# A change to a kernel

A Trainium2 kernel in raw Bass. Each change is traced through the code before it is run; then its result is given, and at the end why.

## The inputs

From the reference program:

~~~python
kernel_name = 'mk_macaron_d1_jaxref_r4_82ab8d'
~~~

The reference program's inputs, by name, type and shape:

~~~text
L0_attn_x: float32 [8, 1024, 256]
L0_attn_w_qkv: float32 [768, 256]
L0_attn_w_gated: float32 [256, 256]
L0_attn_w_proj: float32 [256, 256]
L0_attn_gn_weight: float32 [256]
L0_attn_gn_bias: float32 [256]
L0_ffn_router_w: float32 [256, 8]
L0_ffn_w1: float32 [8, 256, 1024]
L0_ffn_w2: float32 [8, 1024, 256]
L0_ffn_bias: float32 [1, 1, 256]
~~~

## The kernel

This version passes the check below. Parts that the changes do not touch are left out, as marked.

~~~python
import numpy as np
import concourse.bass as bass
from concourse import mybir
from contextlib import ExitStack
DT = mybir.dt
ALU = mybir.AluOpType
ACT = mybir.ActivationFunctionType
AX = mybir.AxisListType
P = 128
B, T, C = 8, 1024, 256
N = B * T
NT = T // P
KC = C // P
H, D = 16, 16
HH = H // KC
HB = P // 2
E, TOPK, FF = 8, 2, 1024
# ... lines 18 to 35 left out
        at += n
    return out, at
# ... lines 38 to 48 stand in the diff
        m = bank_of(kind, b, j)
        nth[m][kind, b, j] = len(nth[m]) + 1 + (B * NT if m == 0 else 0)
    for b in range(-1, B):
        for kind, shift, j in BANK_FILLS:
# ... lines 53 to 55 left out
    for kind, shift, j in DRAIN_FILLS:
        fill(kind, B + shift, j)
    return nth
def macaron_kernel(nc, x_in, w_qkv, w_gated, w_proj, gn_w, gn_b, router_w, w1, w2, f_bias,
# ... lines 60 to 62 left out
    with ctx:
        def sb(name, shape, dt=fp32, mem=ctx):
            return mem.enter_context(nc.sbuf_tensor(name, shape, dt))
        def sems(prefix, names):
# ... lines 67 to 72 stand in the diff
        K_ = {n: cst[:, a:b] for n, (a, b) in at.items()}
        ident, before, causal, headmean = (K_[n] for n in ("ident", "before", "causal", "headmean"))
# ... lines 75 to 97 stand in the diff
        pos = sb("pos", [P, TOPK, NT, E])
        base = sb("base", [P, TOPK, E])
        rank0 = sb("rank0", [P, TOPK, E])
        red = sb("red", [P, 4, NT])
# ... lines 102 to 107 left out
        with ExitStack() as mem:
# ... lines 109 to 122 left out
            wraw = sb("wraw", [P, 10, C], fp32, mem)
        rope = sb("rope", [P, NT, 2, 2 * C])
        xnh, xnl = sb("xnh", [P, KC, T], f32r), sb("xnl", [P, KC, T], f32r)
        qk = sb("qk", [P, 2, 2 * C])
        qkT = sb("qkT", [P, 2, 2 * KC, P])
        qm = sb("qm", [P, 2, KC, 2, P])
# ... lines 129 to 135 stand in the diff
        ygh, ygl = sb("ygh", [P, KC, T], f32r), sb("ygl", [P, KC, T], f32r)
        banks = ctx.enter_context(nc.psum_tensor("bank", [P, 8, 512], fp32))
        bank = [banks[:, i, :] for i in range(8)]
        nth = fill_numbers()
# ... lines 140 to 155 stand in the diff
        def tile_sum(j, t, end):
            if end:
                return bank[2 + 2 * (j % 2) + t][:, 0:C]
# ... lines 159 to 163 left out
        def _(sp):
# ... lines 165 to 259 left out
            def front_load(b):
                if b >= 1:
                    sp.wait_ge(A.xn, b * NT)
                sp.dma_start(xb[:], acc1_t[b, :, :, :]).then_inc(A.x, 16)
            def residual_load(b):
                if b == B - 1:
# ... lines 266 to 278 stand in the diff
                sp.dma_start(rope[:, t, :, :], rope_in[t, :, :, :]).then_inc(S0.rope, 16)
            front_load(1)
            for b in range(B):
                if b >= 2:
                    residual_store(b - 2)
# ... lines 284 to 292 stand in the diff
            residual_store(B - 1)
            ffn(1)
            sp.wait_ge(F[1].add, NG * GT * 16)
        @block.gpsimd
        def _(pool):
# ... lines 298 to 312 left out
            def half_bias(b, j):
                if not 0 <= b < B:
# ... lines 315 to 322 stand in the diff
            for b in range(B):
# ... lines 324 to 416 left out
            def residual_power(b):
                if 0 <= b < B:
                    power(R[1], lnr, b)
# ... lines 420 to 444 left out
            def drain():
# ... lines 446 to 454 stand in the diff
                half_bias(B - 2, 3)
# ... lines 456 to 461 left out
        def _(pe):
# ... lines 463 to 591 left out
            pe.wait_ge(R[0].sm_r, 2 * B + 1)
            pe.wait_ge(S0.wraw, 48)
            for n in range(20):
                j, k = n // KC, n % KC
# ... lines 596 to 602 stand in the diff
                m = bank_of(kind, b, j)
                if nth[m][kind, b, j] > 1:
                    pe.wait_ge(frees[m], nth[m][kind, b, j] - 1)
                return bank[m], fulls[m]
            def split_product(out, x_h, x_l, w_h, w_l, weights_left=False):
                n = 0
                for k in range(KC):
                    for x, w in ((x_h, w_h), (x_h, w_l), (x_l, w_h)):
                        a, c = (w, x) if weights_left else (x, w)
                        last = pe.matmul(out, a(k), c(k), start=(n == 0), stop=(n == 3 * KC - 1))
                        n += 1
                return last
            def w_parts(first, n):
                return (lambda k: wTh[:, k, first:first + n]), (lambda k: wTl[:, k, first:first + n])
            def x_parts(first, n):
                return (lambda k: xnh[:, k, first:first + n]), (lambda k: xnl[:, k, first:first + n])
# ... lines 619 to 627 left out
            def project(n):
# ... lines 629 to 634 left out
                split_product(bank[0][:], *x_parts(i * P, P), *w_parts(W_QK, 2 * C)).then_inc(A.qk, 1)
            def project_values(n):
                if not 0 <= n < B * NT:
                    return
# ... lines 639 to 645 stand in the diff
                m, half = j % 2, j // 2
                pe.wait_ge(A.t_r, nth[2]["front", b, 2 * half + 1])
                o, full = claim("gate", b, j)
                split_product(o[:], *x_parts(half * 512, 512), *w_parts(W_G + m * P, P), True).then_inc(full, 1)
            def turn(n):
# ... lines 651 to 653 left out
                o, full = claim("turn", n // NT, n % NT)
# ... lines 655 to 715 left out
            def head_means(b):
# ... lines 717 to 719 left out
                o, full = claim("means", b, 0)
                pe.matmul(o[:, 0:KC], headmean, gmv[:, :, 0], start=True, stop=True).then_inc(full, 1)
            def head_variances(b):
                if not 0 <= b < B:
                    return
# ... lines 725 to 781 stand in the diff
                pe.wait_ge(R[1].link, b * LINKS + SCAN_LINK)
                o, full = claim("counts", b, 0)
# ... lines 784 to 786 left out
            def sequence(b):
# ... lines 788 to 792 left out
                turn(n + 1)
                memory(n)
# ... lines 795 to 813 stand in the diff
                new_state(n + 2, 1)
# ... lines 815 to 824 left out
                turn(n + 4)
                memory(n + 3)
                new_state(n + 3, 1)
# ... lines 828 to 838 stand in the diff
                new_state(n + 4, 1)
                gate(b, 2)
                new_state(n + 5, 0)
                project(n + 7)
                memory(n + 4)
# ... lines 844 to 867 stand in the diff
                new_state(n + 7, 0)
                project_values(n + 8)
                attend(n + 6)
# ... lines 871 to 901 stand in the diff
            for n in range(WARM):
                pe.transpose(bank[7][:, 0:P], ident, ident)
# ... lines 904 to 909 left out
            pe.wait_ge(A.v_r, len(nth[1]))
            pe.wait_ge(A.t_r, len(nth[2]))
            ffn(1)
        @block.scalar
# ... lines 914 to 922 stand in the diff
                if b >= 1:
                    if j == NT // 2 - 1:
                        act.wait_ge(R[0].sm, b)
# ... lines 926 to 928 left out
            for b in range(B):
                act.wait_ge(R[0].lnnm, b + 1)
                act.wait_ge(R[0].half, b + 1)
                for j in range(NT // 2):
                    for t in range(2 * j, 2 * j + 2):
                        normalise(R[0], ln0[b], xa[:, b, t, :], xa[:, b], t)
# ... lines 935 to 947 stand in the diff
                    for k in range(KC):
                        act.wait_ge(f.xT, xT_value + k)
                        act.activation(xh[j % 2][:, k, :], bank[6 + k][:], ACT.Copy).then_inc(f.xh, 1)
# ... lines 951 to 1007 left out
            def filled(kind, b, j):
                m = bank_of(kind, b, j)
                act.wait_ge(fulls[m], nth[m][kind, b, j])
                return bank[m], frees[m]
# ... lines 1012 to 1018 left out
            def front_evac(b, j):
                if not 0 <= b < B:
                    return
                o, free = filled("front", b, j)
                act.activation(xnh[:, :, 2 * j * P:(2 * j + 2) * P].rearrange("p k (t x) -> p t k x", t=2),
                               o[:].rearrange("p (t k x) -> p t k x", t=2, k=KC), ACT.Copy).then_inc(A.f, 1)
            def values(n):
                if not 0 <= n < B * NT:
                    return
                o, free = filled("values", n // NT, n % NT)
                if n >= 2:
# ... lines 1030 to 1036 stand in the diff
                o, free = filled("turn", n // NT, n % NT)
                if n >= 2:
                    act.wait_ge(A.y, n - 1)
                full = o[:].rearrange("p (m x) -> p m x", x=P)
# ... lines 1041 to 1076 left out
            def last_head_norm(j):
# ... lines 1078 to 1082 left out
                for k in range(KC):
                    act.activation(by_tile(yg[:, k, :])[:, 2 * j:2 * j + 2, :], spaced(yT[:, k, :])[:, 2 * j:2 * j + 2, :], ACT.Identity,
                                   bias=gsm[:, 6, k:k + 1], scale=gsm[:, 4, k:k + 1]).then_inc(A.yg, 1)
# ... lines 1086 to 1089 left out
            def residual_norm(b, j):
                if not 0 <= b < B:
                    return
                if j == 0:
                    act.wait_ge(R[1].lnnm, b + 1)
# ... lines 1095 to 1114 stand in the diff
                values(n + 1)
# ... lines 1116 to 1127 stand in the diff
                values(n + 3)
# ... lines 1129 to 1154 left out
                front_evac(b + 1, 2)
# ... lines 1156 to 1194 stand in the diff
            ffn(1)
        @block.vector
        def _(dve):
            def tile_stats(S, ln, x, t):
                dve.bn_stats(ln.st[:, t, :], x[:, t, :]).then_inc(S.lnst, 1)
# ... lines 1200 to 1211 left out
            def norm_shift(S, ln, b):
                dve.wait_ge(S.lnrs, b + 1)
                dve.scalar_tensor_tensor(ln.nm[:], ln.mv[:, 0], -0.5, ln.rs[:], ALU.mult, ALU.mult).then_inc(S.lnnm, 1)
# ... lines 1215 to 1220 left out
                def did(ins):
                    ins.then_inc(S.link, 1)
                    n[0] += 1
# ... lines 1224 to 1227 left out
            def choice_steps(r, b):
                S = R[r]
# ... lines 1230 to 1241 left out
            def second_steps(r, b):
                S = R[r]
# ... lines 1244 to 1253 left out
            def first_choices(b):
                S = R[0]
# ... lines 1256 to 1266 left out
            def residual_choices(b):
                if not 0 <= b < B:
# ... lines 1269 to 1285 stand in the diff
            def places(b, part):
                if not 0 <= b < B:
                    return
                S = R[1]
# ... lines 1290 to 1329 left out
            def first_places(b):
                S = R[0]
# ... lines 1332 to 1363 left out
            def slot_entries(r, b):
                if not 0 <= b < B:
                    return
                S = R[r]
                did, after, n = steps(S, b, PLACE_LINK)
                after(PLACE_LINK)
                did(dve.tensor_scalar(sel[:, 4, :], sel[:, 3, :], float(CAP), None, ALU.is_le))
                did(dve.tensor_tensor(sel[:, 5, :], sel[:, 3, :], sel[:, 0, :], ALU.subtract))
                after(PLACE_LINK + 1)
                did(dve.tensor_scalar(sel[:, 6, :], sel[:, 4, :], -BIG, BIG + SLOTS - 1.0, ALU.mult, ALU.add))
                did(dve.scalar_tensor_tensor(pay[:, b, :, 1], sel[:, 2, :], 0.5, sel[:, 4, :], ALU.mult, ALU.mult))
                after(PLACE_LINK + 4)
                dve.tensor_tensor(idx[:, b], sel[:, 5, :], sel[:, 6, :], ALU.add).then_inc(S.pay, 1)
                dve.wait_ge(S.pay, b + 1)
                assert n[0] == LINKS
            def start_route(r):
                dve.memset(base[:], 0.0).then_inc(S0.base, 1)
                if r == 0:
# ... lines 1382 to 1388 stand in the diff
                dve.wait_ge(X0[b], 16)
                for t in range(NT):
                    tile_stats(R[0], ln0[b], xa[:, b], t)
# ... lines 1392 to 1407 left out
            for b in range(B):
# ... lines 1409 to 1413 left out
                slot_entries(0, b)
# ... lines 1415 to 1423 stand in the diff
                    for k in range(KC):
                        dve.wait_ge(f.xh, xh_value + k)
                        dve.tensor_tensor(xl[j % 2][:, k, :], bank[6 + k][:], xh[j % 2][:, k, :].bitcast(fp32), ALU.subtract).then_inc(f.xl, 1)
# ... lines 1427 to 1469 left out
            def front_stats(b, j):
# ... lines 1471 to 1474 left out
                for t in range(2 * j, 2 * j + 2):
                    tile_stats(A, lnf, xb, t)
            def front_variance(b):
# ... lines 1478 to 1485 stand in the diff
                dve.wait_ge(A.f, b * (NT // 2) + j + 1)
                s = slice(2 * j * P, (2 * j + 2) * P)
                wide_k = lambda a: a.rearrange("p k (t x) -> p t k x", t=2)
                dve.tensor_tensor(wide_k(xnl[:, :, s]), bank[2][:].rearrange("p (t k x) -> p t k x", t=2, k=KC), wide_k(xnh[:, :, s].bitcast(fp32)),
                                  ALU.subtract).then_inc(A.t_r, 1)
# ... lines 1491 to 1512 left out
            def carry(n, blk):
                if not 0 <= n < B * NT:
                    return
                dve.wait_ge(A.st, 2 * n + blk + 1)
                if n >= 3:
                    dve.wait_ge(A.y, n - 2)
                dve.tensor_tensor(state[:, (2 * n + blk) % 8, :, :], bank[7][:, 0:KC * 32].rearrange("p (k x) -> p k x", k=KC),
                                  K_["pairmask"].unsqueeze(1).to_broadcast([P, KC, 32]), ALU.mult).then_inc(A.st_r, 1)
# ... lines 1521 to 1593 left out
            def last_low(j):
                s = slice(2 * j * P, (2 * j + 2) * P)
                dve.wait_ge(A.ygh, (B - 1) * KC + j + 1)
                dve.tensor_tensor(ygl[:, :, s], yg[:, :, s], ygh[:, :, s].bitcast(fp32), ALU.subtract).then_inc(A.ygl, 1)
            def residual(b, j):
                if not 0 <= b < B:
# ... lines 1600 to 1619 stand in the diff
            def residual_shift(b):
# ... lines 1621 to 1634 stand in the diff
                rotate(n + 2)
                carry(n + 1, 0)
# ... lines 1637 to 1644 left out
                carry(n + 2, 0)
# ... lines 1646 to 1652 stand in the diff
                places(b - 2, 0)
# ... lines 1654 to 1663 left out
                rotate(n + 5)
# ... lines 1665 to 1675 stand in the diff
                places(b - 2, 3)
# ... lines 1677 to 1752 stand in the diff
            for b in range(-1, B):
# ... lines 1754 to 1769 stand in the diff
ROW = 16
# ... lines 1771 to 1791 left out
    half = np.arange(0, D, 2, dtype=np.float32)
# ... lines 1793 to 1796 left out
    scale = vec[None, :] ** ((t.astype(np.float64) - T // 2) / 512.0)[:, None]
# ... lines 1798 to 1822 left out
~~~

## The check

Each version is built for the chip and then run in the instruction-level simulator with its race detector on. The run must end, and the outputs must be finite and agree with the reference within bounds. A version can fail by a data race, a semaphore race, a deadlock, NaN or inf, wrong values, a read of memory that it has not written, or a refusal by the build. The simulator fills memory that was never written with NaN and refuses most reads of bytes that still belong to an earlier tile.

## Change 1, to the kernel above

~~~diff
--- before.py
+++ after.py
@@ -38,11 +38,11 @@
 class Names(dict):
     __getattr__ = dict.__getitem__
 def bank_of(kind, b, j):
-    if kind == "gate" or kind in ("out", "residual") and b == B - 1:
+    if kind == "gate" or kind == "out" and b == B - 1:
         return 1 + j % 2
-    if kind in ("logits", "back", "counts") and b >= B - 2:
+    if kind == "counts" and b >= B - 2:
         return 0
-    return 2 if kind in ("turn", "front", "residual") else 1
+    return 2 if kind in ("turn", "front") or kind == "out" and j == 1 else 1
 def fill_numbers():
     nth = {0: {}, 1: {}, 2: {}}
     def fill(kind, b, j):
@@ -67,6 +67,7 @@
             return Names({n: ctx.enter_context(nc.semaphore(f"{prefix}_{n}")) for n in names.split()})
         acc1 = nc.dram_tensor("acc1", [ROWS, C], fp32).ap()
         xn_d = nc.dram_tensor("xn_rows", [ROWS, C], fp32).ap()
+        part_d = nc.dram_tensor("logit_parts", [N, E], fp32).ap()
         slot_d = [nc.dram_tensor(f"slot_table{r}", [SLOTS, ROW], fp32).ap() for r in range(2)]
         at, ncol = const_at()
         cst = sb("cst", [P, ncol])
@@ -75,23 +76,25 @@
         ones = sb("ones", [P, P])
         hbias = sb("hbias", [P, C])
         gnw, gnb = sb("gnw", [P, KC]), sb("gnb", [P, KC])
-        rw, rwide = sb("rw", [P, KC, E]), sb("rwide", [P, KC, 32])
-        wTh, wTl = sb("wTh", [P, KC, 5 * C], f32r), sb("wTl", [P, KC, 5 * C], f32r)
-        W_QK, W_V, W_G, W_P = 0, 2 * C, 3 * C, 4 * C
+        rw, rwc = sb("rw", [P, KC, E]), sb("rwc", [P, KC, E])
+        wTh, wTl = sb("wTh", [P, KC, 5 * C + 2 * E], f32r), sb("wTl", [P, KC, 5 * C + 2 * E], f32r)
+        W_QK, W_V, W_G, W_P = 0, 2 * C, 3 * C + E, 4 * C + E
+        W_VR, W_PR = W_V + C, W_P + C
         zrow = sb("zrow", [P, GT, C])
-        xb = sb("xb", [P, NT, C])
-        xr = sb("xr", [P, NT, C])
+        xb_wide, xr_wide = sb("xb", [P, NT, C + E]), sb("xr", [P, NT, C + E])
+        xb, xr = (a[:].rearrange("p t c -> p (t c)")[:, 0:NT * C].rearrange("p (t c) -> p t c", c=C) for a in (xb_wide, xr_wide))
         xn_r = sb("xn_r", [P, NT, C])
+        part, spread = sb("part", [P, 2, NT, E]), sb("spread", [P, 2, NT])
         xrT = sb("xrT", [P, NT, KC, P])
         vz = sb("vz", [P, 2, H * 2 * D])
         def stats(n, mem=ctx):
             return Names(st=sb(n + "_st", [P, NT, 6], fp32, mem), mv=sb(n + "_mv", [P, 5, NT], fp32, mem),
                          rv=sb(n + "_rv", [P, NT], fp32, mem), rs=sb(n + "_rs", [P, NT], fp32, mem), nm=sb(n + "_nm", [P, NT], fp32, mem))
-        rows_of = lambda b: xb if b == B - 1 else xr
+        rows_of = lambda b: xb_wide if b == B - 1 else xr_wide
         lnf, lnr = stats("lnf"), stats("lnr")
         gst, gmv = sb("gst", [P, KC, NT, 6]), sb("gmv", [P, KC, 2])
         gsm, gdv = sb("gsm", [P, 8, KC]), sb("gdv", [P, KC, 2 * NT])
-        dl, ex, d2 = (sb(n, [P, NT, E]) for n in ("dl", "ex", "d2"))
+        dl, ex, d2, dls = (sb(n, [P, NT, E]) for n in ("dl", "ex", "d2", "dls"))
         key = sb("key", [P, TOPK, NT, E])
         oh = sb("oh", [P, TOPK, NT, E])
         cnt, scn = sb("cnt", [P, TOPK, E, NT]), sb("scn", [P, TOPK, E, NT])
@@ -129,7 +132,6 @@
         aw = sb("aw", [P, 2, 2, 2, KC, 2, HB])
         rt1, rt2 = sb("rt1", [P, 2, 2 * C]), sb("rt2", [P, 2, 2 * C])
         state = sb("state", [P, 8, KC, 32])
-        lg = sb("lg", [P, 2 * P])
         xn_f = sb("xn_f", [P, 4, C])
         gT, yT, yg = sb("gT", [P, KC, T]), sb("yT", [P, KC, T]), sb("yg", [P, KC, T])
         y0 = sb("y0", [P, KC, P])
@@ -140,16 +142,18 @@
         S0 = sems("setup", "const vec hvec rw zero acc_z out_z xn_z slot0 slot1 rope wraw wT wTh wTl bias memset base passed")
         X0 = [ctx.enter_context(nc.semaphore(f"first_x{b}")) for b in range(B)]
         RN = "lnst lnmv lnrv lnrs lnnm xn xnst exp link pay scat scat1 stored half "
-        R = [sems(f"route{r}", RN + ("trp xT xT_r sm sm_r cnt stored1 stored2", "x x_last")[r]) for r in range(2)]
+        R = [sems(f"route{r}", RN + ("trp xT xT_r sm sm_r cnt stored1 stored2", "x x_last scaled")[r]) for r in range(2)]
         F = [sems(f"ffn{r}", "w1raw w2raw w1h w1l w2h w2l tab0 tab1 tab2 tab3 rows0 rows1 rows2 rows3 xe0 xe1 xT xh xl up gelu hh hl down y add")
              for r in range(2)]
-        A = sems("attn", "x lnst lnmv lnrv lnrs lnnm xn qk qk_r v v_r t t_r roped sc aw y y_r st st_r f "
+        A = sems("attn", "part x lnst lnmv lnrv lnrs lnnm xn qk qk_r v v_r t t_r roped sc aw y y_r st st_r f "
                          "gst gst2 gmv gs_r glink grs gaff yg moved gated ygh ygl")
         block = ctx.enter_context(nc.Block())
+        col_of = lambda j: j * P + (E if j * P >= 3 * C else 0)
         tok = lambda a: a[0:N, :].rearrange("(b t p) c -> b p t c", t=NT, p=P)
         acc1_t = tok(acc1)
         wide = lambda a: a[0:N, :].rearrange("(b p t) c -> b p t c", t=NT, p=P)
         x_w, acc1_w, xn_w, out_w = wide(x_in), wide(acc1), wide(xn_d), wide(out)
+        part_t, part_w = tok(part_d), wide(part_d)
         spare = lambda a: a[N:ROWS, :].rearrange("(t p) c -> p t c", p=P)
         spaced = lambda a: a.rearrange("p (q t) -> p t q", t=NT)
         by_tile = lambda a: a.rearrange("p (t q) -> p t q", t=NT)
@@ -266,13 +270,21 @@
                     sp.wait_ge(A.xn, B * NT)
                 elif b >= 1:
                     sp.wait_ge(R[1].stored, b * 16)
-                sp.dma_start(rows_of(b)[:], acc1_w[b, :, :, :]).then_inc(R[1].x_last if b == B - 1 else R[1].x, 16)
+                sp.dma_start(rows_of(b)[:, :, 0:C], acc1_w[b, :, :, :]).then_inc(R[1].x_last if b == B - 1 else R[1].x, 16)
+            def part_store(b):
+                sp.wait_ge(A.v_r, nth[1]["values", b, NT - 1])
+                sp.dma_start(part_t[b, :, :, :], part[:, b % 2]).then_inc(A.part, 16)
+            def part_load(b):
+                sp.wait_ge(A.part, b * 16 + 16)
+                if b >= 1:
+                    sp.wait_ge(R[1].link, (b - 1) * LINKS + EXP_LINK)
+                sp.dma_start(rows_of(b)[:, :, C:C + E], part_w[b, :, :, :]).then_inc(R[1].x_last if b == B - 1 else R[1].x, 16)
             def residual_store(b):
                 sp.wait_ge(R[1].xn, b * NT + NT)
                 sp.dma_start(xn_w[b, :, :, :], xn_r[:]).then_inc(R[1].xnst, 16)
             def output_store(b):
                 sp.wait_ge(R[1].half, (b + 1) * (NT // 2))
-                sp.dma_start(out_w[b, :, :, :], rows_of(b)[:]).then_inc(R[1].stored, 16)
+                sp.dma_start(out_w[b, :, :, :], rows_of(b)[:, :, 0:C]).then_inc(R[1].stored, 16)
             sp.wait_ge(F[0].add, NG * GT * 16)
             front_load(0)
             for t in range(NT):
@@ -284,9 +296,13 @@
                     output_store(b - 2)
                 if b >= 1:
                     residual_load(b - 1)
+                    part_store(b - 1)
+                    part_load(b - 1)
                 if b + 2 < B:
                     front_load(b + 2)
             residual_load(B - 1)
+            part_store(B - 1)
+            part_load(B - 1)
             residual_store(B - 2)
             sp.wait_ge(A.y, B * NT)
             ffn_weights(1)
@@ -315,8 +331,8 @@
                     return
                 pool.wait_ge(R[1].xn, b * NT + 2 * j + 2)
                 two = slice(2 * j, 2 * j + 2)
-                x = rows_of(b)
-                pool.tensor_tensor(x[:, two, :], x[:, two, :], hbias[:].unsqueeze(1).to_broadcast([P, 2, C]), ALU.add).then_inc(R[1].half, 1)
+                x = rows_of(b)[:, two, 0:C]
+                pool.tensor_tensor(x, x, hbias[:].unsqueeze(1).to_broadcast([P, 2, C]), ALU.add).then_inc(R[1].half, 1)
             for b in range(3):
                 power(R[0], ln0[b], b)
             pool.wait_ge(S0.slot0, 16)
@@ -446,9 +462,9 @@
                 head_power(B - 1)
                 for j in range(1, NT // 2):
                     slots(B - 3, j)
-                residual_power(B - 1)
                 for j in range(NT // 2):
                     slots(B - 2, j)
+                residual_power(B - 1)
                 for j in range(NT // 2):
                     slots(B - 1, j)
                 half_bias(B - 2, 2)
@@ -596,7 +612,16 @@
                 if n >= 4:
                     pe.wait_ge(S0.wTl, n - 3)
                 pe.transpose(bank[n % 4][:, 0:P], wraw[:, j, k * P:(k + 1) * P], ident).then_inc(S0.wT, 1)
-            pe.wait_ge(S0.wTl, 20)
+            for k in range(KC):
+                last = pe.matmul(bank[4][:, 0:E], ones[:], rw[:, k, :], start=(k == 0), stop=(k == KC - 1))
+            last.then_inc(S0.wT, 1)
+            pe.wait_ge(S0.bias, 2)
+            for k in range(KC):
+                for j in range(KC):
+                    last = pe.matmul(bank[5][:, k * E:(k + 1) * E], wraw[:, 8 + j, k * P:(k + 1) * P], rwc[:, j, :],
+                                     start=(j == 0), stop=(j == KC - 1))
+            last.then_inc(S0.wT, 1)
+            pe.wait_ge(S0.wTl, 22)
             ffn(0)
             fulls, frees = {0: A.qk, 1: A.v, 2: A.t}, {0: A.qk_r, 1: A.v_r, 2: A.t_r}
             def claim(kind, b, j):
@@ -639,7 +664,7 @@
                 b, i = n // NT, n % NT
                 pe.wait_ge(A.t_r, nth[2]["front", b, i // 2])
                 o, full = claim("values", b, i)
-                split_product(o[:, 0:C], *x_parts(i * P, P), *w_parts(W_V, C)).then_inc(full, 1)
+                split_product(o[:, 0:C + E], *x_parts(i * P, P), *w_parts(W_V, C + E)).then_inc(full, 1)
             def gate(b, j):
                 if not 0 <= b < B:
                     return
@@ -725,57 +750,13 @@
                 pe.wait_ge(A.gs_r, b + 1)
                 o, full = claim("variances", b, 0)
                 pe.matmul(o[:, 0:KC], headmean, gsm[:, 1, :], start=True, stop=True).then_inc(full, 1)
-            def out_pair(b, j):
-                if not 0 <= b < B:
-                    return
-                pe.wait_ge(A.ygl, b * KC + (j + 1 if b == B - 1 else KC))
+            def out_tile(b, j):
+                if not 0 <= b < B:
+                    return
+                pe.wait_ge(A.ygl, b * KC + (j // 2 + 1 if b == B - 1 else KC))
                 o, full = claim("out", b, j)
-                for t in range(2):
-                    s = slice((2 * j + t) * P, (2 * j + t + 1) * P)
-                    last = split_product(o[:, t * C:(t + 1) * C], lambda k: ygh[:, k, s], lambda k: ygl[:, k, s], *w_parts(W_P, C))
-                last.then_inc(full, 1)
-            def residual_pair(b, j):
-                if not 0 <= b < B:
-                    return
-                pe.wait_ge(R[1].xn, b * NT + 2 * j + 2)
-                o, full = claim("residual", b, j)
-                for t in range(2):
-                    for k in range(KC):
-                        last = pe.transpose(o[:, (t * KC + k) * P:(t * KC + k + 1) * P], xn_r[:, 2 * j + t, k * P:(k + 1) * P], ident)
-                last.then_inc(full, 1)
-            def logits(b):
-                if not 0 <= b < B:
-                    return
-                for j in (NT // 2 - 2, NT // 2 - 1):
-                    m = bank_of("residual", b, j)
-                    pe.wait_ge(frees[m], nth[m]["residual", b, j])
-                if b == 0:
-                    pe.wait_ge(S0.base, 6)
-                o, full = claim("logits", b, 0)
-                for k in range(KC):
-                    for g in range(4):
-                        last = pe.matmul(o[g * 32:(g + 1) * 32, 0:2 * P], rwide[:, k, :], xrT[:, 2 * g:2 * g + 2, k, :],
-                                         start=(k == 0), stop=(k == KC - 1), skip_group_check=True)
-                last.then_inc(full, 1)
-            def last_logits():
-                z = B - 1
-                o, full = claim("logits", z, 0)
-                for gs in (range(3), range(3, 4)):
-                    for g in gs:
-                        m = bank_of("residual", z, g)
-                        pe.wait_ge(frees[m], nth[m]["residual", z, g])
-                    for k in range(KC):
-                        for g in gs:
-                            last = pe.matmul(o[g * 32:(g + 1) * 32, 0:2 * P], rwide[:, k, :], xrT[:, 2 * g:2 * g + 2, k, :],
-                                             start=(k == 0), stop=(k == KC - 1), skip_group_check=True)
-                last.then_inc(full, 1)
-            def logits_back(b):
-                if not 0 <= b < B:
-                    return
-                o, full = claim("back", b, 0)
-                for j in range(2):
-                    last = pe.transpose(o[:, j * P:(j + 1) * P], lg[:, j * P:(j + 1) * P], ident)
-                last.then_inc(full, 1)
+                s = slice(j * P, (j + 1) * P)
+                split_product(o[:, 0:C + E], lambda k: ygh[:, k, s], lambda k: ygl[:, k, s], *w_parts(W_P, C + E)).then_inc(full, 1)
             def counts(b):
                 if not 0 <= b < B:
                     return
@@ -795,19 +776,15 @@
                 new_state(n + 1, 0)
                 head_means(b - 1)
                 attend(n)
-                residual_pair(b - 2, 2)
                 scores(n + 1, 0)
                 new_state(n + 1, 1)
                 head_variances(b - 1)
-                residual_pair(b - 2, 3)
                 project(n + 3)
                 project_values(n + 2)
                 turn(n + 2)
                 scores(n + 1, 1)
                 new_state(n + 2, 0)
-                logits(b - 2)
                 memory(n + 1)
-                logits_back(b - 2)
                 scores(n + 2, 0)
                 project(n + 4)
                 attend(n + 1)
@@ -828,11 +805,12 @@
                 scores(n + 3, 1)
                 project_values(n + 4)
                 gate(b, 1)
-                out_pair(b - 1, 0)
+                out_tile(b - 1, 0)
                 scores(n + 4, 0)
                 attend(n + 3)
                 new_state(n + 4, 0)
                 scores(n + 4, 1)
+                out_tile(b - 1, 1)
                 project(n + 6)
                 project_values(n + 5)
                 turn(n + 5)
@@ -844,24 +822,26 @@
                 front_pair(b + 1, 0)
                 new_state(n + 5, 1)
                 attend(n + 4)
+                out_tile(b - 1, 2)
                 scores(n + 5, 0)
-                out_pair(b - 1, 1)
+                out_tile(b - 1, 3)
                 turn(n + 6)
                 memory(n + 5)
                 scores(n + 5, 1)
                 project_values(n + 6)
                 gate(b, 3)
-                out_pair(b - 1, 2)
+                out_tile(b - 1, 4)
                 attend(n + 5)
                 front_pair(b + 1, 1)
                 project_values(n + 7)
                 new_state(n + 6, 0)
                 scores(n + 6, 0)
-                out_pair(b - 1, 3)
+                out_tile(b - 1, 5)
                 turn(n + 7)
                 new_state(n + 6, 1)
                 scores(n + 6, 1)
                 project(n + 8)
+                out_tile(b - 1, 6)
                 front_pair(b + 1, 2)
                 memory(n + 6)
                 scores(n + 7, 0)
@@ -871,31 +851,20 @@
                 new_state(n + 7, 1)
                 turn(n + 8)
                 scores(n + 7, 1)
+                out_tile(b - 1, 7)
                 new_state(n + 8, 0)
                 project(n + 9)
                 front_pair(b + 1, 3)
                 memory(n + 7)
                 attend(n + 7)
-                residual_pair(b - 1, 0)
                 new_state(n + 8, 1)
-                residual_pair(b - 1, 1)
             def drain():
                 a, z = B - 2, B - 1
                 head_means(z)
-                residual_pair(a, 2)
                 head_variances(z)
-                residual_pair(a, 3)
-                logits(a)
-                logits_back(a)
-                for j in range(NT // 2):
-                    out_pair(z, j)
-                residual_pair(z, 0)
-                residual_pair(z, 1)
                 counts(a)
-                residual_pair(z, 2)
-                residual_pair(z, 3)
-                last_logits()
-                logits_back(z)
+                for j in range(NT):
+                    out_tile(z, j)
                 counts(z)
             pe.wait_ge(F[0].y, NG * GT)
             pe.wait_ge(A.x, 16)
@@ -914,9 +883,9 @@
         def _(act):
             def normalise(S, ln, dst, src, t):
                 act.activation(dst, src[:, t, :], ACT.Identity, bias=ln.nm[:, t:t + 1], scale=ln.rs[:, t:t + 1]).then_inc(S.xn, 1)
-            def exponents(S, b):
-                act.wait_ge(S.link, b * LINKS + EXP_LINK)
-                act.activation(ex[:], dl[:], ACT.Exp).then_inc(S.exp, 1)
+            def first_exponents(b):
+                act.wait_ge(R[0].link, b * LINKS + EXP_LINK)
+                act.activation(ex[:], dl[:], ACT.Exp).then_inc(R[0].exp, 1)
             def first_evac(b, j):
                 n = b * (NT // 2) + j
                 act.wait_ge(R[0].trp, n + 1)
@@ -935,13 +904,13 @@
                     if j >= 1:
                         first_evac(b, j - 1)
                 if b >= 1:
-                    exponents(R[0], b - 1)
+                    first_exponents(b - 1)
                 first_evac(b, NT // 2 - 1)
-            exponents(R[0], B - 1)
+            first_exponents(B - 1)
             for n in range(20):
                 j, k = n // KC, n % KC
                 act.wait_ge(S0.wT, n + 1)
-                act.activation(wTh[:, k, j * P:(j + 1) * P], bank[n % 4][:, 0:P], ACT.Copy).then_inc(S0.wTh, 1)
+                act.activation(wTh[:, k, col_of(j):col_of(j) + P], bank[n % 4][:, 0:P], ACT.Copy).then_inc(S0.wTh, 1)
             def ffn(r):
                 f = F[r]
                 def split_x(j, xT_value):
@@ -1030,7 +999,13 @@
                     act.wait_ge(A.y, n - 1)
                     act.wait_ge(A.st, 2 * (n - 2) + 2)
                 dst = vz[:, n % 2, :].rearrange("p (m a y) -> p m a y", a=4, y=D)[:, :, 0:4:3, :]
-                act.activation(dst, o[:, 0:C].rearrange("p (m a y) -> p m a y", a=2, y=D), ACT.Copy).then_inc(free, 1)
+                b, i = n // NT, n % NT
+                if i == 0:
+                    act.wait_ge(A.lnnm, b + 1)
+                    if b >= 2:
+                        act.wait_ge(A.part, (b - 1) * 16)
+                act.activation(dst, o[:, 0:C].rearrange("p (m a y) -> p m a y", a=2, y=D), ACT.Copy)
+                act.activation(part[:, b % 2, i, :], o[:, C:C + E], ACT.Copy, scale=spread[:, b % 2, i:i + 1]).then_inc(free, 1)
             def queries(n):
                 if not 0 <= n < B * NT:
                     return
@@ -1095,20 +1070,11 @@
                     if b >= 1:
                         act.wait_ge(R[1].xnst, b * 16)
                 for t in range(2 * j, 2 * j + 2):
-                    normalise(R[1], lnr, xn_r[:, t, :], rows_of(b), t)
-            def residual_evac(b, j):
-                if not 0 <= b < B:
-                    return
-                o, free = filled("residual", b, j)
-                act.activation(xrT[:, 2 * j:2 * j + 2, :, :].rearrange("p t k x -> p (t k x)"), o[:], ACT.Copy).then_inc(free, 1)
-            def logits_copy(b):
-                if not 0 <= b < B:
-                    return
-                o, free = filled("logits", b, 0)
-                act.activation(lg[:], o[:, 0:2 * P], ACT.Copy).then_inc(free, 1)
+                    normalise(R[1], lnr, xn_r[:, t, :], rows_of(b)[:, :, 0:C], t)
             def choice_exponents(b):
                 if 0 <= b < B:
-                    exponents(R[1], b)
+                    act.wait_ge(R[1].scaled, 2 * b + 2)
+                    act.activation(ex[:], dls[:], ACT.Exp).then_inc(R[1].exp, 1)
             def sequence(b):
                 n = b * NT
                 output(n - 1)
@@ -1116,12 +1082,9 @@
                 residual_norm(b - 2, 2)
                 queries(n + 1)
                 residual_norm(b - 2, 3)
-                residual_evac(b - 2, 2)
                 output(n)
-                residual_evac(b - 2, 3)
                 values(n + 2)
                 queries(n + 2)
-                logits_copy(b - 2)
                 head_norm(b - 1, 0)
                 head_norm(b - 1, 1)
                 output(n + 1)
@@ -1156,39 +1119,29 @@
                 output(n + 6)
                 values(n + 8)
                 queries(n + 8)
+                front_evac(b + 1, 3)
                 residual_norm(b - 1, 0)
-                front_evac(b + 1, 3)
                 residual_norm(b - 1, 1)
                 if b == B - 1:
                     output(n + 7)
-                residual_evac(b - 1, 0)
-                residual_evac(b - 1, 1)
             def drain():
                 a, z = B - 2, B - 1
                 residual_norm(a, 2)
                 residual_norm(a, 3)
-                residual_evac(a, 2)
-                residual_evac(a, 3)
+                choice_exponents(a)
                 last_head_norm(0)
                 last_head_norm(1)
                 last_high(0)
-                logits_copy(a)
                 last_head_norm(2)
                 last_high(1)
                 last_head_norm(3)
                 last_high(2)
                 last_high(3)
-                choice_exponents(a)
                 residual_norm(z, 0)
+                choice_exponents(z)
                 residual_norm(z, 1)
-                residual_evac(z, 0)
                 residual_norm(z, 2)
-                residual_evac(z, 1)
                 residual_norm(z, 3)
-                residual_evac(z, 2)
-                residual_evac(z, 3)
-                logits_copy(z)
-                choice_exponents(z)
             for b in range(-1, B):
                 sequence(b)
             drain()
@@ -1269,17 +1222,23 @@
                     return
                 S = R[1]
                 did, after, n = steps(S, b, 0)
-                grid = lambda a: a.rearrange("p (g j) e -> p j g e", j=2)
-                m = bank_of("back", b, 0)
-                logit = bank[m][:, 0:2 * P].rearrange("p (j g e) -> p j g e", j=2, g=4)[:, :, :, 0:E]
-                dve.wait_ge(fulls[m], nth[m]["back", b, 0])
-                did(dve.tensor_reduce(red[:, 0, :].rearrange("p (g j) -> p j g", j=2), logit, AX.X, ALU.max))
+                for j in (NT - 1, NT - 2 if b == B - 1 else 1):
+                    m = bank_of("out", b, j)
+                    dve.wait_ge(frees[m], nth[m]["out", b, j])
+                logit = rows_of(b)[:, :, C:C + E]
+                did(dve.tensor_reduce(red[:, 0, :], logit, AX.X, ALU.max))
                 after(1)
-                dve.tensor_tensor(grid(dl[:]), logit, red[:, 0, :].rearrange("p (g j) -> p j g", j=2).unsqueeze(3).to_broadcast([P, 2, 4, E]), ALU.subtract)\
-                    .then_inc(frees[m], 1)
-                dve.wait_ge(frees[m], nth[m]["back", b, 0])
-                did(dve.tensor_scalar(dl[:], dl[:], -87.0, None, ALU.max))
+                did(dve.tensor_tensor(dl[:], logit, over_e(red[:, 0, :]), ALU.subtract))
                 assert n[0] == EXP_LINK
+            def exponent_scale(b):
+                if not 0 <= b < B:
+                    return
+                S = R[1]
+                dve.wait_ge(S.lnrs, b + 1)
+                dve.wait_ge(S.link, b * LINKS + EXP_LINK)
+                dve.tensor_tensor(dls[:], dl[:], over_e(lnr.rs[:]), ALU.mult).then_inc(S.scaled, 1)
+                dve.wait_ge(S.scaled, 2 * b + 1)
+                dve.tensor_scalar(dls[:], dls[:], -87.0, None, ALU.max).then_inc(S.scaled, 1)
             def choice_part(b, part):
                 if 0 <= b < B:
                     (choice_steps, second_steps)[part](1, b)
@@ -1382,7 +1341,7 @@
                     dve.memset(pay_rows[:, :, 2 * RT:], 0.0).then_inc(S0.base, 1)
                     for k in range(TOPK):
                         dve.tensor_copy(pay[:, :, k * NT:(k + 1) * NT, 0].bitcast(u32), K_["ids"].rearrange("p (b t) -> p b t", b=B)).then_inc(S0.base, 1)
-                dve.wait_ge(S0.base, (4, 7)[r])
+                dve.wait_ge(S0.base, (4, 5)[r])
                 if r == 0:
                     dve.sem_inc(R[r].sm_r, 1)
             def first_stats(b):
@@ -1415,9 +1374,20 @@
             dve.wait_ge(S0.vec, 64)
             for n in range(20):
                 j, k = n // KC, n % KC
-                w = slice(j * P, (j + 1) * P)
+                w = slice(col_of(j), col_of(j) + P)
                 dve.wait_ge(S0.wTh, n + 1)
                 dve.tensor_tensor(wTl[:, k, w], bank[n % 4][:, 0:P], wTh[:, k, w].bitcast(fp32), ALU.subtract).then_inc(S0.wTl, 1)
+            dve.wait_ge(S0.wT, 21)
+            dve.scalar_tensor_tensor(rwc[:], bank[4][:, 0:E].unsqueeze(1).to_broadcast([P, KC, E]), -1.0 / C, rw[:], ALU.mult, ALU.add).then_inc(S0.bias, 1)
+            dve.wait_ge(S0.bias, 2)
+            dve.tensor_copy(wTh[:, :, W_VR:W_VR + E], rwc[:]).then_inc(S0.bias, 1)
+            dve.wait_ge(S0.bias, 3)
+            dve.tensor_tensor(wTl[:, :, W_VR:W_VR + E], rwc[:], wTh[:, :, W_VR:W_VR + E].bitcast(fp32), ALU.subtract).then_inc(S0.wTl, 1)
+            dve.wait_ge(S0.wT, 22)
+            mixed = bank[5][:, 0:KC * E].rearrange("p (k e) -> p k e", k=KC)
+            dve.tensor_copy(wTh[:, :, W_PR:W_PR + E], mixed).then_inc(S0.bias, 1)
+            dve.wait_ge(S0.bias, 4)
+            dve.tensor_tensor(wTl[:, :, W_PR:W_PR + E], mixed, wTh[:, :, W_PR:W_PR + E].bitcast(fp32), ALU.subtract).then_inc(S0.wTl, 1)
             def ffn(r):
                 f = F[r]
                 def split_x(j, xh_value):
@@ -1478,8 +1448,13 @@
                 if 0 <= b < B:
                     norm_stats(A, lnf, b)
             def front_shift(b):
-                if 0 <= b < B:
-                    norm_shift(A, lnf, b)
+                if not 0 <= b < B:
+                    return
+                if b >= 2:
+                    dve.wait_ge(A.v_r, nth[1]["values", b - 2, NT - 1])
+                dve.wait_ge(A.lnrs, b + 1)
+                dve.tensor_tensor(spread[:, b % 2, :], lnf.rv[:], lnf.rs[:], ALU.mult)
+                norm_shift(A, lnf, b)
             def front_low(b, j):
                 if not 0 <= b < B:
                     return
@@ -1600,20 +1575,18 @@
                     return
                 if j == 0:
                     if b == B - 1:
-                        dve.wait_ge(R[1].x_last, 16)
+                        dve.wait_ge(R[1].x_last, 32)
                     else:
-                        dve.wait_ge(R[1].x, b * 16 + 16)
+                        dve.wait_ge(R[1].x, b * 32 + 32)
                 m = bank_of("out", b, j)
                 dve.wait_ge(fulls[m], nth[m]["out", b, j])
-                two = rows_of(b)[:, 2 * j:2 * j + 2, :].rearrange("p t c -> p (t c)")
-                dve.tensor_tensor(two, two, bank[m][:], ALU.add).then_inc(frees[m], 1)
+                dve.tensor_tensor(rows_of(b)[:, j, :], rows_of(b)[:, j, :], bank[m][:, 0:C + E], ALU.add).then_inc(frees[m], 1)
             def residual_stats(b, j):
                 if not 0 <= b < B:
                     return
                 m = bank_of("out", b, j)
                 dve.wait_ge(frees[m], nth[m]["out", b, j])
-                for t in range(2 * j, 2 * j + 2):
-                    tile_stats(R[1], lnr, rows_of(b), t)
+                tile_stats(R[1], lnr, rows_of(b)[:, :, 0:C], j)
             def residual_variance(b):
                 if 0 <= b < B:
                     norm_stats(R[1], lnr, b)
@@ -1621,14 +1594,12 @@
                 if 0 <= b < B:
                     norm_shift(R[1], lnr, b)
             def start_residual():
-                dve.memset(rwide[:], 0.0).then_inc(S0.base, 1)
-                dve.wait_ge(S0.base, 5)
-                dve.tensor_copy(rwide[:, :, 0:E], rw[:]).then_inc(S0.base, 1)
                 start_route(1)
             def sequence(b):
                 n = b * NT
                 mask(n, 0)
                 channel_stats(n - 1)
+                residual_choices(b - 2)
                 front_stats(b + 1, 0)
                 channels(b - 1)
                 mask(n, 1)
@@ -1646,7 +1617,7 @@
                 channel_stats(n)
                 affine(b - 1)
                 front_stats(b + 1, 3)
-                residual_choices(b - 2)
+                exponent_scale(b - 2)
                 mask(n + 2, 0)
                 choice_part(b - 2, 0)
                 choice_part(b - 2, 1)
@@ -1665,11 +1636,12 @@
                 carry(n + 3, 1)
                 mask(n + 3, 1)
                 front_variance(b + 1)
+                residual(b - 1, 0)
                 mask(n + 4, 0)
                 places(b - 2, 2)
                 carry(n + 4, 0)
-                residual(b - 1, 0)
                 mask(n + 4, 1)
+                residual(b - 1, 1)
                 rotate(n + 6)
                 front_shift(b + 1)
                 carry(n + 4, 1)
@@ -1677,76 +1649,96 @@
                 places(b - 2, 4)
                 carry(n + 5, 0)
                 rotate(n + 7)
+                residual(b - 1, 2)
                 slot_entries(1, b - 2)
+                residual_stats(b - 1, 0)
                 front_low(b + 1, 0)
+                carry(n + 5, 1)
                 mask(n + 5, 0)
-                residual(b - 1, 1)
-                residual_stats(b - 1, 0)
+                residual(b - 1, 3)
+                residual_stats(b - 1, 1)
+                residual_stats(b - 1, 2)
                 channel_stats(n + 1)
                 channel_stats(n + 2)
-                carry(n + 5, 1)
                 mask(n + 5, 1)
-                residual_stats(b - 1, 1)
+                residual(b - 1, 4)
+                residual_stats(b - 1, 3)
                 channel_stats(n + 3)
-                residual(b - 1, 2)
-                residual_stats(b - 1, 2)
                 channel_stats(n + 4)
                 front_low(b + 1, 1)
+                residual_stats(b - 1, 4)
                 carry(n + 6, 0)
                 mask(n + 6, 0)
-                residual(b - 1, 3)
-                residual_stats(b - 1, 3)
+                residual(b - 1, 5)
+                residual_stats(b - 1, 5)
+                carry(n + 6, 1)
                 mask(n + 6, 1)
-                carry(n + 6, 1)
                 rotate(n + 8)
-                residual_variance(b - 1)
+                residual(b - 1, 6)
+                residual_stats(b - 1, 6)
+                front_low(b + 1, 2)
                 carry(n + 7, 0)
-                front_low(b + 1, 2)
                 mask(n + 7, 0)
                 carry(n + 7, 1)
                 channel_stats(n + 5)
                 mask(n + 7, 1)
-                residual_shift(b - 1)
+                residual(b - 1, 7)
+                residual_stats(b - 1, 7)
                 carry(n + 8, 0)
+                residual_variance(b - 1)
                 rotate(n + 9)
                 front_low(b + 1, 3)
                 channel_stats(n + 6)
+                residual_shift(b - 1)
                 carry(n + 8, 1)
             def drain():
                 a, z = B - 2, B - 1
+                residual_choices(a)
+                choice_part(a, 0)
+                exponent_scale(a)
+                choice_part(a, 1)
+                places(a, 0)
                 channel_stats(B * NT - 1)
                 channels(z)
                 about_head(z)
+                places(a, 1)
+                places(a, 2)
                 head_variance(z)
+                places(a, 3)
+                places(a, 4)
                 affine(z)
+                slot_entries(1, a)
                 last_gating(0)
                 last_gating(1)
                 last_low(0)
                 last_gating(2)
                 last_low(1)
                 residual(z, 0)
-                residual_stats(z, 0)
+                residual(z, 1)
                 last_gating(3)
                 last_low(2)
-                residual(z, 1)
+                residual(z, 2)
+                residual(z, 3)
+                last_low(3)
+                residual_stats(z, 0)
                 residual_stats(z, 1)
-                last_low(3)
-                residual(z, 2)
+                residual(z, 4)
+                residual(z, 5)
                 residual_stats(z, 2)
-                residual(z, 3)
                 residual_stats(z, 3)
-                residual_variance(z)
-                residual_choices(a)
-                choice_part(a, 0)
-                residual_shift(z)
-                choice_part(a, 1)
-                for part in range(5):
-                    places(a, part)
-                slot_entries(1, a)
+                residual(z, 6)
+                residual(z, 7)
                 residual_choices(z)
                 choice_part(z, 0)
                 choice_part(z, 1)
-                for part in range(5):
+                places(z, 0)
+                for j in range(4, NT):
+                    residual_stats(z, j)
+                residual_variance(z)
+                places(z, 1)
+                residual_shift(z)
+                exponent_scale(z)
+                for part in range(2, 5):
                     places(z, part)
                 slot_entries(1, z)
             start_residual()
@@ -1754,16 +1746,13 @@
                 sequence(b)
             drain()
             ffn(1)
-BANK_FILLS = (("values", 0, 1), ("turn", 0, 1), ("means", -1, 0), ("residual", -2, 2), ("variances", -1, 0),
-              ("residual", -2, 3), ("values", 0, 2), ("turn", 0, 2), ("logits", -2, 0), ("back", -2, 0),
+BANK_FILLS = (("values", 0, 1), ("turn", 0, 1), ("means", -1, 0), ("variances", -1, 0), ("values", 0, 2), ("turn", 0, 2),
               ("values", 0, 3), ("turn", 0, 3), ("counts", -2, 0), ("gate", 0, 0), ("turn", 0, 4), ("values", 0, 4),
-              ("gate", 0, 1), ("out", -1, 0), ("values", 0, 5), ("turn", 0, 5), ("gate", 0, 2), ("front", 1, 0),
-              ("out", -1, 1), ("turn", 0, 6), ("values", 0, 6), ("gate", 0, 3), ("out", -1, 2), ("front", 1, 1),
-              ("values", 0, 7), ("out", -1, 3), ("turn", 0, 7), ("front", 1, 2), ("values", 0, 8), ("turn", 0, 8),
-              ("front", 1, 3), ("residual", -1, 0), ("residual", -1, 1))
-DRAIN_FILLS = (("means", -1, 0), ("residual", -2, 2), ("variances", -1, 0), ("residual", -2, 3), ("logits", -2, 0), ("back", -2, 0),
-               ("out", -1, 0), ("out", -1, 1), ("out", -1, 2), ("out", -1, 3), ("residual", -1, 0), ("residual", -1, 1),
-               ("counts", -2, 0), ("residual", -1, 2), ("residual", -1, 3), ("logits", -1, 0), ("back", -1, 0), ("counts", -1, 0))
+              ("gate", 0, 1), ("out", -1, 0), ("out", -1, 1), ("values", 0, 5), ("turn", 0, 5), ("gate", 0, 2), ("out", -1, 2),
+              ("front", 1, 0), ("out", -1, 3), ("turn", 0, 6), ("values", 0, 6), ("gate", 0, 3), ("out", -1, 4), ("front", 1, 1),
+              ("values", 0, 7), ("out", -1, 5), ("turn", 0, 7), ("out", -1, 6), ("front", 1, 2), ("values", 0, 8), ("turn", 0, 8),
+              ("out", -1, 7), ("front", 1, 3))
+DRAIN_FILLS = (("means", -1, 0), ("variances", -1, 0), ("counts", -2, 0)) + tuple(("out", -1, j) for j in range(NT)) + (("counts", -1, 0),)
 EXP_LINK, MID_LINK, OH_LINK, SCAN_LINK, PLACE_LINK, LINKS = 2, 7, 11, 13, 22, 26
 GLINKS = 8
 WARM = 27
~~~

### Trace

1. Hunks in order.
- `bank_of`: `out` in banks 1 and 2; `residual`, `logits`, `back` kinds gone.
- New DRAM `part_d`; SBUF `rwc`, `part`, `spread`, `dls`; wider weights, wider `xb_wide`/`xr_wide`; `rwide` and `lg` gone.
- Semaphores `A.part`, `R[1].scaled`; `col_of`.
- SP: `part_store`, `part_load`, sliced loads and stores.
- Pool: sliced half bias; `residual_power(B-1)` moved.
- PE: setup products in banks 4 and 5; `values` and `out` are C+E wide; residual transposes and logits removed.
- ACT: `part` written in `values`; exponents from `dls`; evacuations removed.
- DVE: weight columns, `spread`, per-tile `residual`, choices from SBUF, `exponent_scale`, new order.
- Fill tables rewritten.

2. Algebra. `rwc` is `rw` minus its channel mean, since `ones` times `rw` gives column sums and the factor is -1/C. Its columns sum to zero, so x@rwc = (1/rs)·(xn@rwc). `spread` is `rv*rs`, which is 1/rs if `power` raises to -0.5; that body is left out. The front and the residual both load `acc1`, so x is the same. `out` adds y·Wp·rwc from `W_PR`. The sum times `lnr.rs` is the logit. Selection on unscaled `dl` keeps the order because rs is positive, and scaling precedes the clamp at -87. The math closes.

3. Weight columns. j=4,5 go to 512..767, `W_VR`=768..775, j=6,7 to 776..1031 (`W_G`=776), j=8,9 to 1032..1287 (`W_P`=1032), `W_PR`=1288..1295. The width is 1280+16=1296. Exact. The product `wraw[:, 8 + j, k*P:...]` against `rwc[:, j, :]` contracts output channels and leaves input channel k. Right.

4. Setup semaphores. `wT`: 20 transposes, then 21 and 22. `wTl`: 20+1+1=22, as PE waits. `bias`: the waits at 2, 3, 4 fit one earlier increment, whose line is left out. Could bank 4 still be read by route 0? Transpose 19 waited `wTl` 16, which DVE reaches only after its first-route work, and `wTh` orders ACT likewise. Bank 5 is written after `bias` 2 and read after `wT` 22. PE enters `ffn(0)` only after 22, so both reads are finished. Is `rw` loaded for DVE? `wT` 21 comes from a PE product that reads it; PE's own wait for `rw` and `ones` is in left-out lines.

5. `wraw` lies in `mem`, whose bytes `rope` and others reuse once `mem` closes. PE now reads it a little later. The rope load comes after `F[0].add`, which needs `ffn(0)` on PE, behind these products. Some other first writes to aliased buffers are left out.

6. `S0.base`: 4 for route 0, then the memset of `base` gives 5. `(4, 5)` matches the removed two increments.

7. Fills against PE order. Bank 1 in the middle: values 4, out 0, values 5, gate 2, out 2, out 3, values 6, out 4, values 7, out 5, out 6, values 8, out 7. PE issues these in that order where printed. Bank 2: turn 4, gate 1, out 1, turn 5, front 0, turn 6, gate 3, front 1, turn 7, front 2, turn 8, front 3. PE agrees; front 0 before out 2 swaps different banks only. In the drain: means, variances, counts(a) at bank 0 number 65, outs alternating 1 and 2, counts(z) number 66.

8. Can the slower hand-off deadlock? On DVE, `residual(b-1,0)` precedes `mask(n+4,0)`, and PE issues out 0 before `scores(n+4,0)`. `residual(b-1,1)` precedes `rotate(n+6)`, PE out 1 precedes `project(n+6)`. Out 2 needs front 0, whose norm needs `front_shift(b+1)`, already issued. Out 3 follows `scores(n+5,0)`; DVE needs `carry(n+5,1)` and that mask first. Turn 6 needs `front_low(b+1,0)`, issued before `residual(b-1,3)`. Out 5 follows `scores(n+6,0)`, out 6 follows `project(n+8)`, out 7 follows `scores(n+7,1)`, each in DVE's order. `residual_shift` now follows `front_low(b+1,3)`, and ACT runs `front_evac(b+1,3)` before `residual_norm(b-1,0)`. That moved line prevents a cycle.

9. SP and `part`. In loop b=1: residual_load(0), part_store(0) after values 7, part_load(0). `R[1].x` reaches 32, as `b * 32 + 32` says. At b=1 it is 64; load 1 waits `stored` 16, which lies beyond the 32 wait, so counts do not mix. The last batch uses `x_last` 32. Both increments are full DMA counts, and the total closes both. The DRAM round trip waits `A.part`, so its read is ordered. `part` slot reuse for batch 2 waits `A.part` 16; SP issues that store in loop 1, before `values` of batch 2 needs it. Store and load use `tok` and `wide`, the same permutation as `acc1`.

10. Shared rows. `xb` is packed in the first NT*C words of `xb_wide`, while batch 7 uses pitch 264. `residual_load(B-1)` waits `A.xn` 64, so packed reads are done; `part_load` follows on SP. For `xr_wide`, the new load of columns C.. waits `link` (b-1)*26+2, after the subtraction read them. `residual_load` may overlap choices of the previous batch, but 0:C and C:C+E are disjoint bytes.

11. `spread` has no increment. It stands before the `lnnm` instruction on DVE, and the first ACT copy of `values` stands before the freeing one. The Trainium skill (PSUM page) calls ScalarE and VectorE queues strict FIFO, and the later instruction's increment fires at its completion. These are cross-engine hand-offs, not the stale same-engine read. Slot reuse waits `v_r` of values b-2.

12. Lost edges. Removed residual transposes had tied choices to `xn`. May Pool rewrite `lnr.rs` while ACT still normalises b-2? ACT issues `choice_exponents(a)` after `residual_norm(a,3)`, and DVE must consume `exp` before `slot_entries(1, a)`, ahead of `residual_variance(z)`. The exact exp wait is left out. `dls` is waited with `scaled` at 2b+1 before the clamp and 2b+2 in ACT; `dl` has been read by then.

13. Choices wait frees for out 7 (bank 1) and out 1 (bank 2); for the last batch 7 and 6 cover banks 2 and 1. All tiles are covered by bank order.

14. Drain z. `choice_part(z,0)`, `(z,1)`, `places(z,0)`, `places(z,1)` precede `exponent_scale(z)`. If one of them waited `exp` 8, the kernel would hang. Their bodies are left out; nothing printed shows such a wait. `residual_shift(z)` needs Pool's power, now behind slots(B-2), whose payload DVE completed earlier. PE's counts(a) follows the z variances, which need `about_head(z)`; DVE issues that before `places(a,1)`. `places(a,0)` before it could hang only by waiting for counts; part 0 is not printed.

15. Legality and space. A 264-column fp32 output is 1056 bytes, inside one bank. DVE reads one PSUM operand per instruction. SBUF growth is about 1408 bytes per partition at the peak, while `mem` is open. `over_e` is defined, if anywhere, in left-out lines.

16. Weighing. No printed line yields a fault. The riskiest new access is the unsignalled `spread` read by ACT, closed by `act.wait_ge(A.lnnm, b + 1)` after in-order DVE work. The remaining doubt is a hang in the drain from an unseen wait on `exp` or counts. The forecast is a pass.

Verdict before the run: it passes the check (chance of passing: 77 in 100).

### Result

The version passed the check. It also gave the right result on a Trainium2 chip.

## Why change 1 passed

A near version deadlocked:

~~~text
DeadlockException: Deadlock detected!
simulate(): machine quiescent with 49 timeline(s) still parked — deadlock:
  core 0 I-18094: parked on SemWait { wait: SyncWait { sync_type: semaphore, id: 153, ant_name: Some("route1_lnnm"), wait_mode: sem_ge_imm, wait_value: Some(1), wait_reg: None }, receive_overhead_ns: 8 }
  core 0 I-1976: parked on SemWait { wait: SyncWait { sync_type: semaphore, id: 154, ant_name: Some("route1_xn"), wait_mode: sem_ge_imm, wait_value: Some(2), wait_reg: None }, receive_overhead_ns: 35 }
[cut]
~~~

From that version to this one:

~~~diff
--- before.py
+++ after.py
@@ -1120,6 +1120,6 @@
                 values(n + 8)
                 queries(n + 8)
+                front_evac(b + 1, 3)
                 residual_norm(b - 1, 0)
-                front_evac(b + 1, 3)
                 residual_norm(b - 1, 1)
                 if b == B - 1:
~~~

The place most easily broken is the hand-off between ACT and DVE at the end of `sequence`. The change moves DVE's `residual_shift(b - 1)` behind `front_low(b + 1, 3)`. That subtraction waits on `A.f`, which `front_evac(b + 1, 3)` increments on ACT. ACT's `residual_norm(b - 1, 0)` in turn waits for `R[1].lnnm`, which `residual_shift` increments. ACT must therefore issue `front_evac(b + 1, 3)` first, and this version does.

The near version differs only in putting `residual_norm(b - 1, 0)` first. At b=1 ACT parks in `act.wait_ge(R[1].lnnm, b + 1)` of batch 0, which is the printed `route1_lnnm` wait for 1. DVE likely parks in `front_low(2, 3)` on `A.f` >= 12; the cut message does not show it. The printed `route1_xn` wait for 2 fits Pool's `half_bias(0, 0)`, which hangs downstream of the missing normalisations.

In the kernel before the change that same ACT order was safe, because `residual_shift(b - 1)` stood before `front_low(b + 1, 3)`. The deciding rule is that an engine does not pass its own unmet wait. It follows from the per-engine order in the code, the skill pages' separate instruction streams and strict FIFO for ScalarE and VectorE, and the message.

The trace in hindsight. The forecast was right. Step 8 decided it: "That moved line prevents a cycle" names the very line in which the near version differs. Step 16 ranks the `spread` read as the riskiest access instead, though the near run shows the ACT order to be a real risk.

The recount gives 1296 weight columns, `A.part` 16 for batch 2, counts numbers 65 and 66, and 1408 bytes of growth.

Steps 2, 4, 5, 12, 14 and 15 left something to unseen lines: `power`, the other setup waits, buffer aliasing, the `exp` and counts waits, and `over_e`. The pass and the chip result settle the drain doubt for this version.

To carry over. When a change moves a producer on one engine behind another wait, check that the engine serving that wait issues its increment before its own wait on the moved producer. Trace both queues with the batch indices filled in, here `front_evac(b + 1, 3)` against `residual_norm(b - 1, 0)`.
